# A change to a kernel

A Trainium2 kernel in Tile for eight cores. Each change is traced through the code before it is run; then its result is given, and at the end why.

## The inputs

From the reference program:

~~~python
kernel_name = 'mk_recurrent_d2_jaxref_r8_580015'
~~~

The reference program's inputs, by name, type and shape, before any split over the cores:

~~~text
L0_attn_x: bfloat16 [8, 512, 128]
L0_attn_Wq: bfloat16 [128, 1024]
L0_attn_Wk: bfloat16 [128, 1024]
L0_attn_Wv: bfloat16 [128, 1024]
L0_attn_pre_proj: bfloat16 [16, 16]
L0_attn_post_proj: bfloat16 [16, 16]
L0_attn_mem_k: bfloat16 [16, 16, 64]
L0_attn_mem_v: bfloat16 [16, 16, 64]
L0_attn_Wo: bfloat16 [1024, 128]
L0_attn_bo: bfloat16 [128]
L0_ffn_W1: bfloat16 [8, 128, 256]
L0_ffn_b1: bfloat16 [8, 256]
L0_ffn_W3: bfloat16 [8, 128, 256]
L0_ffn_b3: bfloat16 [8, 256]
L0_ffn_W2: bfloat16 [8, 256, 128]
L0_ffn_b2: bfloat16 [8, 128]
L0_ffn_Wg: bfloat16 [128, 8]
L0_ffn_bg: bfloat16 [8]
L0_ffn_Wf: bfloat16 [128, 128]
L0_ffn_bf: bfloat16 [128]
L1_attn_norm_w: bfloat16 [128]
L1_attn_norm_b: bfloat16 [128]
L1_attn_qkv_w: bfloat16 [384, 128]
L1_attn_qkv_b: bfloat16 [384]
L1_attn_proj_w: bfloat16 [128, 128]
L1_attn_proj_b: bfloat16 [128]
L1_ffn_Wr: bfloat16 [128, 8]
L1_ffn_W1: bfloat16 [8, 128, 512]
L1_ffn_b1: bfloat16 [8, 512]
L1_ffn_W2: bfloat16 [8, 512, 128]
L1_ffn_b2: bfloat16 [8, 128]
~~~

## The kernel

This version passes the check below. Parts that the changes do not touch are left out, as marked.

~~~python
import concourse.bass as bass
from concourse import mybir
F32 = mybir.dt.float32
F16 = mybir.dt.float16
BF = mybir.dt.bfloat16
ALU = mybir.AluOpType
ACT = mybir.ActivationFunctionType
AX = mybir.AxisListType
ALL = ("core_a", "core_b", "hbm")
SC = 1024.0
EPS = 1e-5
def input_shard_spec():
# ... lines 13 to 15 left out
def kernel(tc, ins, outs):
    nc = tc.nc
    ins = {k: v[:] for k, v in ins.items()}
    out = outs[0]
    pid = nc.scalar.partition_id()
    V, S, G, T = nc.vector, nc.scalar, nc.gpsimd, nc.tensor
    with tc.sbuf_pool(name="cst", bufs=1) as cst, tc.sbuf_pool(name="wrk", bufs=2) as wrk, tc.psum_pool(
        name="ps", bufs=1
    ) as ps, tc.manual_schedule():
        def big(dt=F32, n=512):
            return ps.tile([128, n], dt, name="big", tag="big", bufs=4)
        def pt(dt=F32, n=512):
            return ps.tile([128, n], dt, name="pt", tag="pt", bufs=3)
        def acc():
            return ps.tile([128, 512], F32, name="acc", tag="acc", bufs=1)
        def C(shape, dt, name, tag=None):
            return cst.tile(shape, dt, name=name, tag=tag or name)
        x_sb = C([128, 4, 128], BF, "x_sb")
        wqk = C([128, 2, 1024], BF, "wqk", "sh_qk")
        wq, wk = wqk[:, 0], wqk[:, 1]
        wv = C([128, 1024], BF, "wv")
        wo = C([128, 8, 128], BF, "wo")
        pre_o = C([16, 2], BF, "pre_o")
        postT_o = C([16, 2], BF, "postT_o")
        pf = C([16, 2, 16], BF, "pf")
        memkv = C([128, 2, 2, 64], BF, "memkv")
        wg = C([128, 8], BF, "wg")
        w13 = C([128, 2, 8, 256], BF, "w13", "sh_ct")
        w1, w3 = w13[:, 0], w13[:, 1]
        w2 = C([128, 16, 128], BF, "w2", "sh_d1")
        rows = C([64, 128], BF, "rows")
        brow = C([1, 128 * 3 + 8 + 384 + 1024], BF, "brow")
        o_bo, o_bf, o_pb, o_bg, o_qkv, o_b2 = 0, 128, 256, 384, 392, 776
        b2l0 = C([8, 128], BF, "b2l0")
        b1l1 = C([8, 512], BF, "b1l1")
        wf = C([128, 128], BF, "wf")
        qkvw = C([128, 3, 128], BF, "qkvw")
        projw = C([128, 128], BF, "projw")
        wr = C([128, 8], BF, "wr")
        w1b = C([128, 8, 512], BF, "w1b", "sh_w1b")
        w2b = C([128, 8, 4, 128], BF, "w2b")
# ... lines 57 to 82 stand in the diff
        ld(out=brow[:, o_bo : o_bo + 128], in_=ins["L0_attn_bo"].unsqueeze(0))
        ld(out=brow[:, o_bf : o_bf + 128], in_=ins["L0_ffn_bf"].unsqueeze(0))
        ld(out=wf[:], in_=ins["L0_ffn_Wf"])
        ld(out=qkvw[:], in_=ins["L1_attn_qkv_w"].rearrange("(r p) c -> p r c", p=128))
        ld(out=projw[:], in_=ins["L1_attn_proj_w"])
        ld(out=brow[:, o_pb : o_pb + 128], in_=ins["L1_attn_proj_b"].unsqueeze(0))
        ld(out=brow[:, o_qkv : o_qkv + 384], in_=ins["L1_attn_qkv_b"].unsqueeze(0))
        ld(out=wr[:], in_=ins["L1_ffn_Wr"])
        ld(out=brow[:, o_b2 : o_b2 + 1024], in_=ins["L1_ffn_b2"].rearrange("e c -> (e c)").unsqueeze(0))
        ld(out=b1l1[:], in_=ins["L1_ffn_b1"])
        ident = C([128, 128], F32, "ident")
        identb = C([128, 128], BF, "identb")
        identh = C([128, 128], F16, "identh")
        identk = C([128, 128], F16, "identk")
        cmask = C([128, 128], F16, "cmask")
        ones = C([128, 128], BF, "ones")
        ones32 = C([1, 128], F32, "ones32")
        ltri = C([128, 128], BF, "ltri")
        iota = C([128, 80], F32, "iota")
# ... lines 102 to 108 stand in the diff
        V.memset(mhalf[:], -0.5)
        G.memset(ident[:], 0.0)
        G.affine_select(
            out=ident[:], in_=ident[:], pattern=[[-1, 128]], compare_op=ALU.not_equal, fill=1.0, base=0, channel_multiplier=1
        )
        V.memset(ones[:], 1.0)
        V.memset(ones32[:], 1.0)
        V.memset(bd[:], 0.0)
# ... lines 117 to 122 stand in the diff
            return lambda: V.bn_aggr(dst, st[:])
        mv = C([128, 4, 2], F32, "mv")
        ag = [norm_stats(x_sb[:, b], mv[:, b]) for b in range(4)]
        for f in ag:
            f()
        rs = C([128, 4], F32, "rs")
        V.tensor_scalar(rs[:], mv[:, :, 1], EPS, None, op0=ALU.add)
        rstd = C([128, 4], F32, "rstd")
        G.tensor_tensor(rstd[:], rs[:], mhalf[:, 0:4], op=ALU.pow)
# ... lines 132 to 280 stand in the diff
        bvc = C([128, 1], F16, "bvc")
        pp2 = C([128, 2, 2, 16], F32, "pp2")
        kronk = C([128, 2, 16, 16], F32, "kronk")
        kronv = C([128, 2, 16, 16], F16, "kronv")
        tk = C([128, 2, 128], F32, "tk")
        zv = C([128, 2, 128], F16, "zv")
        rh = C([128, 16, 16], F16, "rh")
# ... lines 288 to 348 stand in the diff
        def y_one(k):
            p = big()
            r, o = k // 2, (k % 2) * 128
            mh, ml = every[:, r, o : o + 128], every[:, r, 256 + o : 384 + o]
            T.matmul(p[:], mh, xh[:], start=True, stop=False)
            T.matmul(p[:], mh, xl[:], start=False, stop=False)
            T.matmul(p[:], ml, xh[:], start=False, stop=True)
            S.copy(yh[:, k], p[:])
            V.tensor_tensor(yl[:, k], p[:], yh[:, k], op=ALU.subtract)
        def mem_d(b):
            p = pt()
            ib = slice(b * 128, b * 128 + 128)
            rhf, rlf = rh[:].rearrange("p k m -> p (k m)"), rl[:].rearrange("p k m -> p (k m)")
            T.matmul(p[:, 0:256], xh[:, ib], rhf, start=True, stop=False)
            T.matmul(p[:, 0:256], xh[:, ib], rlf, start=False, stop=False)
            T.matmul(p[:, 0:256], xl[:, ib], rhf, start=False, stop=True)
            cat[b] = wrk.tile([128, 16, 32], F32, name="cat", bufs=2)
            S.copy(cat[b][:, :, 8:24], p[:, 0:256].rearrange("p (k m) -> p k m", m=16))
        def u_quarter(jb, q):
            p = pt()
            T.matmul(p[:], xh[:, jb * 128 : jb * 128 + 128], every[:, 2 * q : 2 * q + 2, 512:768], start=True, stop=True)
            S.copy(u[:, jb, 4 * q : 4 * q + 4].rearrange("p h c -> p (h c)"), p[:])
        x1 = C([128, 4, 128], F32, "x1", "xn32")
# ... lines 372 to 377 left out
        CT = C([80, 8, 512], F16, "CT", "sh_ct")
        wr32 = C([128, 8], F32, "wr32")
        qkb32 = C([1, 256], F32, "qkb32")
        g0 = C([128, 4, 128], F32, "g0")
# ... lines 382 to 389 stand in the diff
            pv = p[:].rearrange("p (b c) -> p b c", b=4)
            S.activation(th[:], pv, ACT.Tanh, scale=0.5)
            yield
            V.scalar_tensor_tensor(g0[:], th[:], 1.0, pv, op0=ALU.add, op1=ALU.mult)
            yield
            t = pt(BF, 1024)
            T.transpose(t[:, 0:32], rows[32:64], identb[32:64, 32:64])
            for r in range(2):
                T.transpose(t[:, 128 + 128 * r : 256 + 128 * r], qkvw[:, r], identb[:])
            T.transpose(t[:, 384:512], projw[:], identb[:])
            yield
            S.copy(wqkT[:], t[:, 128:384])
            S.copy(projT[:], t[:, 384:512])
            V.tensor_copy(cols[:, 32:64], t[:, 0:32])
            G.tensor_copy(bvc[:], cols[:, 36:37])
            G.tensor_copy(wr32[:], wr[:])
            G.tensor_copy(qkb32[:], brow[:, o_qkv : o_qkv + 256])
            G.memset(ltri[:], 1.0)
            G.affine_select(
                out=ltri[:], in_=ltri[:], pattern=[[1, 128]], compare_op=ALU.is_gt, fill=0.0, base=0, channel_multiplier=-1
            )
            G.iota(iota[:], pattern=[[1, 80]], base=0, channel_multiplier=0, allow_small_or_imprecise_dtypes=True)
            G.tensor_copy(sel80[:], ident[0:8, 0:8].unsqueeze(2).to_broadcast([8, 8, 80]))
            yield
            for q in range(4):
                u_quarter(1, q)
                yield
        def u_bg(jb):
            for q in range(4):
                u_quarter(jb, q)
                yield
        def layer1_block(b, s_ps):
            bs = slice(b * 128, b * 128 + 128)
# ... lines 423 to 487 left out
            V.tensor_tensor(
                D1[:, b],
                po[:].unsqueeze(2).to_broadcast([128, 8, 80]),
                iota[:].unsqueeze(1).to_broadcast([128, 8, 80]),
                op=ALU.is_equal,
            )
            dp = wrk.tile([128, 8, 80], F16, name="dp")
            for q in range(4):
                yield
                G.tensor_tensor(
                    dp[:, 2 * q : 2 * q + 2],
                    D1[:, b, 2 * q : 2 * q + 2],
                    p1[:, 2 * q : 2 * q + 2].unsqueeze(2).to_broadcast([128, 2, 80]),
                    op=ALU.mult,
                )
            yield
            mt = pt(F16, 1024)
            for e in range(8):
                T.transpose(mt[0:80, e * 128 : e * 128 + 128], dp[:, e], identh[:])
            yield
# ... lines 508 to 520 stand in the diff
        dof = {}
        etile = {}
        plan = {}
        def at(step, phase, f):
            plan.setdefault((step, phase), []).append(f)
        def flush(step, phase):
# ... lines 527 to 588 stand in the diff
                    identh[:].unsqueeze(1).to_broadcast([128, k, 128]),
# ... lines 590 to 642 stand in the diff
            if b not in s_of:
                s_of[b] = acc()
                T.matmul(s_of[b][:, 0:128], ones[0:1, :], brow[:, o_bo : o_bo + 128], start=True, stop=False)
            f(s_of[b][:, 0:128], avcount[b] == avtotal[b] - 1)
            avcount[b] += 1
            if avcount[b] == avtotal[b]:
# ... lines 649 to 684 stand in the diff
        m = pt()
        for b in range(4):
            T.matmul(m[:, 0:128], qk[:, b, 0:128], qk[:, b, 128:256], start=(b == 0), stop=(b == 3))
        rsq = float(1.0 / (512.0**0.5))
        nm = C([128, 1], F32, "nm")
        V.tensor_reduce(nm[:], m[:, 0:128], axis=AX.X, op=ALU.max)
        V.tensor_scalar(nm[:], nm[:], -rsq, None, op0=ALU.mult)
        pe = C([128, 128], F32, "pe")
        psum_ = C([128, 1], F32, "psum_")
        S.activation(pe[:], m[:, 0:128], ACT.Exp, bias=nm[:], scale=rsq, accum_out=psum_[:])
        V.reciprocal(psum_[:], psum_[:])
        ph = C([128, 128], F16, "ph")
        V.tensor_scalar(ph[:], pe[:], psum_[:], None, op0=ALU.mult)
        m = pt()
        T.matmul(m[:, 0:128], ph[:], projT[:], start=True, stop=True)
        wp = C([128, 128], F16, "wp")
        S.copy(wp[:], m[:, 0:128])
# ... lines 702 to 709 left out
        for b in range(4):
            o = s1_ps[:, b * 128 : b * 128 + 128]
            bs = slice(b * 128, b * 128 + 128)
# ... lines 713 to 725 left out
        for k in range(4):
            for half in range(2):
                hp = big()
                T.matmul(hp[:, 0:320], b1l1[:, k * 128 : k * 128 + 128], se[:, 320 * half : 320 * half + 320], start=True, stop=True, skip_group_check=True)
                for e4 in range(4):
                    e = half * 4 + e4
                    T.matmul(
# ... lines 733 to 737 left out
                        skip_group_check=True,
# ... lines 739 to 744 left out
        for half in range(2):
            yp = yps[half]
            T.matmul(yp[0:80, :], ones[0:1, 0:80], brow[:, o_b2 + 512 * half : o_b2 + 512 * half + 512], start=True, stop=True, skip_group_check=True)
            for e4 in range(4):
                e = half * 4 + e4
                for k in range(4):
                    T.matmul(
# ... lines 752 to 756 left out
                        skip_group_check=True,
# ... lines 758 to 773 left out
        with tc.collective(replica_groups=[list(range(8))], shared_outs=[allx[:]], sems=1) as cc:
            (recv3,) = cc.sems
            cc.remote_dma_broadcast_einops(allx[:], x2[:], remote_sem=recv3, repeat="R p f -> S p R f")
            cc.wait_inc(recv3, 16, acquire=[allx[:]])
# ... lines 778 to 780 left out
~~~

## The check

Each version is built for the chip and then run in the instruction-level simulator with its race detector on. The run must end, and the outputs must be finite and agree with the reference within bounds. A version can fail by a data race, a semaphore race, a deadlock, NaN or inf, wrong values, a read of memory that it has not written, or a refusal by the build. The simulator fills memory that was never written with NaN and refuses most reads of bytes that still belong to an earlier tile. Tile gives a tile its slot at its first write; tiles of one tag take their slots in the order in which the code first writes them, while other ready work may be reordered; a deadlock over slots is found when the kernel is built. The race detector takes semaphore waits and drains, with what follows from them, as order. Queue order serves between TensorE's matmuls and transposes, except in the row-tile case below; on another engine it does not order a compute instruction's write after an earlier compute instruction's read, whatever the distance. It also counts as data races, when nothing orders them, two engines on one PSUM bank and 32-partition quadrant, reads included; two matmuls from different row tiles of one tiling mode into one bank and quadrant; and two Pool instructions in which different Q7 cores both read or both write the same 16 partitions, the cores being counted from each operand's start partition. A wait on an engine's compute instruction covers its earlier compute instructions. Most reads of SBUF or PSUM bytes last written under another tensor's name are refused, padding included.

## Change 1, to the kernel above

~~~diff
--- before.py
+++ after.py
@@ -57,26 +57,27 @@
         V.memset(rows[32:64], 0.0)
         ld = nc.sync.dma_start
         ld2 = nc.scalar.dma_start
+        lg_ = nc.gpsimd.dma_start
+        ld2(out=wk, in_=ins["L0_attn_Wk"])
         ld(out=x_sb[:], in_=ins["L0_attn_x"][0].rearrange("(b p) c -> p b c", p=128))
-        ld2(out=wk, in_=ins["L0_attn_Wk"])
         ld(out=wq, in_=ins["L0_attn_Wq"])
         ld2(out=pre_o[:], in_=ins["L0_attn_pre_proj"][:, bass.ds(pid * 2, 2)])
         ld2(out=postT_o[:], in_=ins["L0_attn_post_proj"][bass.ds(pid * 2, 2), :].rearrange("o k -> k o"))
+        ld(out=w1, in_=ins["L0_ffn_W1"].rearrange("e c h -> c e h"))
+        ld(out=rows[0:16], in_=ins["L0_ffn_b1"].rearrange("e (c p) -> (e c) p", p=128))
+        ld(out=rows[16:32], in_=ins["L0_ffn_b3"].rearrange("e (c p) -> (e c) p", p=128))
+        ld(out=w3, in_=ins["L0_ffn_W3"].rearrange("e c h -> c e h"))
+        ld(out=wg[:], in_=ins["L0_ffn_Wg"])
+        ld(out=brow[:, o_bg : o_bg + 8], in_=ins["L0_ffn_bg"].unsqueeze(0))
         ld(out=wv[:], in_=ins["L0_attn_Wv"])
         ld(out=wo[:], in_=ins["L0_attn_Wo"].rearrange("(c p) o -> p c o", p=128))
-        ld(out=wg[:], in_=ins["L0_ffn_Wg"])
-        ld(out=brow[:, o_bg : o_bg + 8], in_=ins["L0_ffn_bg"].unsqueeze(0))
-        ld(out=rows[0:16], in_=ins["L0_ffn_b1"].rearrange("e (c p) -> (e c) p", p=128))
-        ld(out=rows[16:32], in_=ins["L0_ffn_b3"].rearrange("e (c p) -> (e c) p", p=128))
-        ld(out=w1, in_=ins["L0_ffn_W1"].rearrange("e c h -> c e h"))
-        ld(out=w3, in_=ins["L0_ffn_W3"].rearrange("e c h -> c e h"))
+        ld(out=w2[:], in_=ins["L0_ffn_W2"].rearrange("e (k p) o -> p (e k) o", p=128))
         ld(out=b2l0[:], in_=ins["L0_ffn_b2"])
         for x, nm in enumerate(("L0_attn_mem_k", "L0_attn_mem_v")):
             for two in range(2):
                 ld(out=memkv[:, x, two], in_=ins[nm].rearrange("(c two) m d -> two c m d", two=2)[two])
         ld(out=pf[:, 0], in_=ins["L0_attn_pre_proj"])
         ld(out=pf[:, 1], in_=ins["L0_attn_post_proj"])
-        ld(out=w2[:], in_=ins["L0_ffn_W2"].rearrange("e (k p) o -> p (e k) o", p=128))
         ld(out=rows[32:33], in_=ins["L1_attn_norm_w"].unsqueeze(0))
         ld(out=rows[33:34], in_=ins["L1_attn_norm_b"].unsqueeze(0))
         ld(out=rows[34:37], in_=ins["L1_attn_qkv_b"].rearrange("(r p) -> r p", p=128))
@@ -102,7 +103,6 @@
         mhalf = C([128, 8], F32, "mhalf")
         sel64 = C([16, 16, 64], BF, "sel64")
         sel16 = C([16, 16, 16], BF, "sel16")
-        sel128 = C([8, 8, 128], F16, "sel128")
         sel80 = C([8, 8, 80], BF, "sel80")
         mask16 = C([128, 16], F32, "mask16")
         bd = C([128, 2, 8, 2, 16], BF, "bd")
@@ -117,6 +117,8 @@
         V.tensor_copy(identb[:], ident[:])
         V.tensor_copy(sel64[:], ident[0:16, 0:16].unsqueeze(2).to_broadcast([16, 16, 64]))
         S.preload_act_table(ACT.Exp)
+        G.tensor_copy(sel16[:], ident[0:16, 0:16].unsqueeze(2).to_broadcast([16, 16, 16]))
+        G.tensor_copy(identh[:], ident[:])
         def norm_stats(src, dst):
             st = wrk.tile([128, 6], F32, name="bnst", bufs=4)
             V.bn_stats(st[:], src)
@@ -132,149 +134,34 @@
         tk_ = pt(BF, 1024)
         for c in range(8):
             T.transpose(tk_[:, c * 128 : (c + 1) * 128], wk[:, c * 128 : (c + 1) * 128], identb[:])
-        tq_ = big(BF, 1024)
+        tq_ = pt(BF, 1024)
         for c in range(8):
             T.transpose(tq_[:, c * 128 : (c + 1) * 128], wq[:, c * 128 : (c + 1) * 128], identb[:])
         wqT = C([128, 8, 128], F32, "wqT")
         S.copy(wqT[:], tq_[:, 0:1024].rearrange("p (c a) -> p c a", a=128))
-        m = acc()
-        for c in range(8):
-            T.matmul(m[:, c * 2 : c * 2 + 2], sel64[:, 2 * c : 2 * c + 2].rearrange("p a b -> p (a b)"), pre_o[:], start=True, stop=True)
-            T.matmul(m[:, 16 + c * 2 : 18 + c * 2], sel64[:, 2 * c : 2 * c + 2].rearrange("p a b -> p (a b)"), postT_o[:], start=True, stop=True)
-        preP = C([128, 8, 2], F32, "preP")
-        V.tensor_scalar(preP[:], m[:, 0:16].rearrange("p (c o) -> p c o", o=2), SC * 0.125, None, op0=ALU.mult)
-        postP = C([128, 8, 2], F32, "postP")
-        V.tensor_copy(postP[:], m[:, 16:32].rearrange("p (c o) -> p c o", o=2))
-        wks = C([128, 8, 2, 128], F32, "wks", "sh_w1b")
+        V.tensor_reduce(mask16[:], ident[:].rearrange("p (g m) -> p m g", m=16), axis=AX.X, op=ALU.add)
         xn32 = C([128, 4, 128], F32, "xn32")
-        for c0 in range(0, 8, 4):
-            sl = slice(c0, c0 + 4)
-            V.tensor_tensor(
-                wks[:, sl],
-                tk_[:, c0 * 128 : c0 * 128 + 512].rearrange("p (c a) -> p c a", a=128).unsqueeze(2).to_broadcast([128, 4, 2, 128]),
-                preP[:, sl].unsqueeze(3).to_broadcast([128, 4, 2, 128]),
-                op=ALU.mult,
-            )
-            for b in range(c0 // 2, c0 // 2 + 2):
-                V.tensor_scalar(
-                    xn32[:, b], x_sb[:, b], mv[:, b, 0:1], rstd[:, b : b + 1], op0=ALU.subtract, op1=ALU.mult
-                )
+        for b in range(4):
+            V.tensor_scalar(xn32[:, b], x_sb[:, b], mv[:, b, 0:1], rstd[:, b : b + 1], op0=ALU.subtract, op1=ALU.mult)
         xh = C([128, 512], F16, "xh")
         xl = C([128, 512], F16, "xl")
-        mp = big()
-        for c in range(8):
-            T.matmul(mp[:, 0:256], wqT[:, c], wks[:, c].rearrange("p o b -> p (o b)"), start=(c == 0), stop=(c == 7))
-            if c == 3:
-                p = big()
-                for b in range(4):
-                    T.transpose(p[:, b * 128 : (b + 1) * 128], xn32[:, b], ident[:])
-                S.copy(xh[:], p[:, 0:512])
-                V.tensor_tensor(xl[:], p[:, 0:512], xh[:], op=ALU.subtract)
-        wos = C([128, 8, 2, 128], F16, "wos", "sh_ht")
-        for c0 in range(0, 8, 4):
-            sl = slice(c0, c0 + 4)
-            G.tensor_tensor(
-                wos[:, sl],
-                wo[:, sl].unsqueeze(2).to_broadcast([128, 4, 2, 128]),
-                postP[:, sl].unsqueeze(3).to_broadcast([128, 4, 2, 128]),
-                op=ALU.mult,
-            )
-        wvT = C([128, 8, 128], BF, "wvT")
-        tv_ = pt(BF, 1024)
-        for c in range(8):
-            T.transpose(tv_[:, c * 128 : (c + 1) * 128], wv[:, c * 128 : (c + 1) * 128], identb[:])
-        S.copy(wvT[:], tv_[:].rearrange("p (c a) -> p c a", a=128))
-        mine = C([128, 768], F16, "mine")
-        every = C([128, 8, 768], F16, "every", "sh_ev")
-        S.copy(mine[:, 0:256], mp[:, 0:256])
-        V.tensor_tensor(mine[:, 256:512], mp[:, 0:256], mine[:, 0:256], op=ALU.subtract)
-        p = pt()
-        for c in range(8):
-            T.matmul(p[:, 0:256], wvT[:, c], wos[:, c].rearrange("p o b -> p (o b)"), start=(c == 0), stop=(c == 7))
-        V.tensor_copy(mine[:, 512:768], p[:, 0:256])
+        p = big()
+        for b in range(4):
+            T.transpose(p[:, b * 128 : (b + 1) * 128], xn32[:, b], ident[:])
+        S.copy(xh[:], p[:])
+        V.tensor_tensor(xl[:], p[:], xh[:], op=ALU.subtract)
         G.memset(cmask[:], 0.0)
         G.affine_select(
             out=cmask[:], in_=cmask[:], pattern=[[-1, 128]], compare_op=ALU.is_ge, fill=-60000.0, base=0, channel_multiplier=1
         )
-        with tc.collective(replica_groups=[list(range(8))], shared_outs=[every[:]], sems=1) as cc:
-            (recv,) = cc.sems
-            cc.remote_dma_broadcast_einops(every[:], mine[:], remote_sem=recv, repeat="R p f -> S p R f")
-            V.tensor_copy(sel128[:], ident[0:8, 0:8].unsqueeze(2).to_broadcast([8, 8, 128]))
-            V.tensor_copy(identh[:], ident[:])
-            V.tensor_scalar(identk[:], ident[:], 1024.0, None, op0=ALU.mult)
-            V.tensor_copy(sel16[:], ident[0:16, 0:16].unsqueeze(2).to_broadcast([16, 16, 16]))
-            V.tensor_reduce(mask16[:], ident[:].rearrange("p (g m) -> p m g", m=16), axis=AX.X, op=ALU.add)
-            cols = C([128, 64], F32, "cols")
-            m = acc()
-            for b in range(4):
-                o = m[:, b * 8 : b * 8 + 8]
-                bs = slice(b * 128, b * 128 + 128)
-                T.matmul(o, xh[:, bs], wg[:], start=True, stop=False)
-                T.matmul(o, xl[:, bs], wg[:], start=False, stop=False)
-                T.matmul(o, ones[0:1, :], brow[:, o_bg : o_bg + 8], start=False, stop=True)
-            t = pt(BF, 1024)
-            T.transpose(t[:, 0:32], rows[0:32], identb[0:32, 0:32])
-            V.tensor_copy(cols[:, 0:32], t[:, 0:32])
-            lg = C([128, 4, 8], F32, "lg")
-            V.tensor_copy(lg[:], m[:, 0:32].rearrange("p (b e) -> p b e", e=8))
-            w0 = C([128, 4, 8], F32, "w0")
-            gmx = C([128, 4, 8], F32, "gmx")
-            gex = C([128, 4, 8], F32, "gex")
-            gsm = C([128, 4], F32, "gsm")
-            gse = C([128, 4, 8], F32, "gse")
-            for b in range(4):
-                V.max(gmx[:, b], lg[:, b])
-            V.tensor_tensor(gex[:], lg[:], gmx[:, :, 0:1].to_broadcast([128, 4, 8]), op=ALU.subtract)
-            S.activation(gex[:], gex[:], ACT.Exp)
-            V.tensor_tensor(gse[:], lg[:], gmx[:, :, 1:2].to_broadcast([128, 4, 8]), op=ALU.is_ge)
-            V.tensor_reduce(gsm[:], gex[:], axis=AX.X, op=ALU.add)
-            V.tensor_tensor(gse[:], gex[:], gse[:], op=ALU.mult)
-            V.reciprocal(gsm[:], gsm[:])
-            V.tensor_tensor(w0[:], gse[:], gsm[:].unsqueeze(2).to_broadcast([128, 4, 8]), op=ALU.mult)
-            m = acc()
-            for b in range(4):
-                T.transpose(m[0:8, b * 128 : b * 128 + 128], w0[:, b], ident[:])
-            wT = C([8, 512], F16, "wT")
-            V.tensor_copy(wT[:], m[0:8, :])
-            mx_ps = acc()
-            hws = []
-            def ffn_w2(i):
-                T.matmul(mx_ps[:], w2[:, i], hws[i][:], start=False, stop=(i == 15))
-            T.matmul(mx_ps[:], b2l0[:], wT[:], start=True, stop=False)
-            wb = None
-            pend = None
-            for i in range(16):
-                e, k = i // 2, i % 2
-                hp, hp3 = big(), big()
-                T.matmul(hp[:], w1[:, e, k * 128 : k * 128 + 128], xh[:], start=True, stop=True)
-                T.matmul(hp3[:], w3[:, e, k * 128 : k * 128 + 128], xh[:], start=True, stop=True)
-                if k == 0:
-                    wb_ps = pt()
-                    T.matmul(wb_ps[:], sel128[:, e], wT[:], start=True, stop=True)
-                if i >= 3:
-                    ffn_w2(i - 3)
-                t1 = wrk.tile([128, 512], F32, name="t1", bufs=2)
-                S.activation(t1[:], hp[:], ACT.Identity, bias=cols[:, i : i + 1])
-                if pend is not None:
-                    pend()
-                V.scalar_tensor_tensor(t1[:], hp3[:], cols[:, 16 + i : 17 + i], t1[:], op0=ALU.add, op1=ALU.mult)
-                if k == 0:
-                    wb = wrk.tile([128, 512], F16, name="wb", bufs=3)
-                    V.tensor_copy(wb[:], wb_ps[:])
-                def pend(t1=t1, wb=wb):
-                    hs = wrk.tile([128, 512], F16, name="hs", bufs=3)
-                    S.activation(hs[:], t1[:], ACT.Silu)
-                    hw = wrk.tile([128, 512], F16, name="hw", bufs=3)
-                    G.tensor_tensor(hw[:], hs[:], wb[:], op=ALU.mult)
-                    hws.append(hw)
-            pend()
-            for i in range(13, 16):
-                ffn_w2(i)
-            cc.wait_inc(recv, 16, acquire=[every[:]])
-        ld(out=w1b[:], in_=ins["L1_ffn_W1"].rearrange("e c h -> c e h"))
-        for e in range(8):
-            ld(out=w2b[:, e], in_=ins["L1_ffn_W2"][e].rearrange("(k p) o -> p k o", p=128))
-        mxT = C([128, 512], F16, "mxT")
+        cols = C([128, 64], F32, "cols")
+        preP = C([128, 8, 2], F32, "preP")
+        postP = C([128, 8, 2], F32, "postP")
+        wks = C([128, 8, 2, 128], F32, "wks", "sh_w1b")
+        wos = C([128, 8, 2, 128], F16, "wos", "sh_ht")
+        wvT = C([128, 8, 128], BF, "wvT")
+        mine = C([128, 768], F16, "mine")
+        every = C([128, 8, 768], F16, "every", "sh_ev")
         ppF = C([16, 2, 16], BF, "ppF")
         wqkT = C([128, 256], F32, "wqkT")
         projT = C([128, 128], BF, "projT")
@@ -288,61 +175,197 @@
         rl = C([128, 16, 16], F16, "rl")
         vm = C([128, 2, 128], F16, "vm")
         wqTb = C([128, 8, 128], BF, "wqTb")
-        G.tensor_copy(wqTb[:], wqT[:])
+        mixed = C([128, 4, 128], F32, "mixed")
+        mixT = C([128, 512], F16, "mixT")
+        w0 = C([128, 4, 8], F32, "w0")
+        wT = C([8, 512], F16, "wT")
+        def gates():
+            m = pt()
+            for b in range(4):
+                o = m[:, b * 8 : b * 8 + 8]
+                bs = slice(b * 128, b * 128 + 128)
+                T.matmul(o, xh[:, bs], wg[:], start=True, stop=False)
+                T.matmul(o, xl[:, bs], wg[:], start=False, stop=False)
+                T.matmul(o, ones[0:1, :], brow[:, o_bg : o_bg + 8], start=False, stop=True)
+            lg = C([128, 4, 8], F32, "lg")
+            V.tensor_copy(lg[:], m[:, 0:32].rearrange("p (b e) -> p b e", e=8))
+            gmx = C([128, 4, 8], F32, "gmx")
+            gex = C([128, 4, 8], F32, "gex")
+            gsm = C([128, 4], F32, "gsm")
+            gse = C([128, 4, 8], F32, "gse")
+            for b in range(4):
+                V.max(gmx[:, b], lg[:, b])
+            G.tensor_tensor(gex[:], lg[:], gmx[:, :, 0:1].to_broadcast([128, 4, 8]), op=ALU.subtract)
+            S.activation(gex[:], gex[:], ACT.Exp)
+            yield
+            V.tensor_tensor(gse[:], lg[:], gmx[:, :, 1:2].to_broadcast([128, 4, 8]), op=ALU.is_ge)
+            V.tensor_reduce(gsm[:], gex[:], axis=AX.X, op=ALU.add)
+            G.tensor_tensor(gse[:], gex[:], gse[:], op=ALU.mult)
+            yield
+            V.reciprocal(gsm[:], gsm[:])
+            G.tensor_tensor(w0[:], gse[:], gsm[:].unsqueeze(2).to_broadcast([128, 4, 8]), op=ALU.mult)
+            yield
+            m = pt()
+            for b in range(4):
+                T.transpose(m[0:8, b * 128 : b * 128 + 128], w0[:, b], ident[:])
+            V.tensor_copy(wT[:], m[0:8, :])
+            yield
+            m = pt()
+            for b in range(4):
+                T.matmul(m[:, b * 128 : b * 128 + 128], wT[:, b * 128 : b * 128 + 128], b2l0[:], start=True, stop=True)
+            S.copy(mixed[:].rearrange("p b o -> p (b o)"), m[:])
+        def fold():
+            mp = acc()
+            m = big()
+            for c in range(8):
+                sl = sel64[:, 2 * c : 2 * c + 2].rearrange("p a b -> p (a b)")
+                T.matmul(m[:, c * 2 : c * 2 + 2], sl, pre_o[:], start=True, stop=True)
+                T.matmul(m[:, 16 + c * 2 : 18 + c * 2], sl, postT_o[:], start=True, stop=True)
+            V.tensor_scalar(preP[:], m[:, 0:16].rearrange("p (c o) -> p c o", o=2), SC * 0.125, None, op0=ALU.mult)
+            V.tensor_copy(postP[:], m[:, 16:32].rearrange("p (c o) -> p c o", o=2))
+            yield
+            for c0 in (0, 4):
+                sl = slice(c0, c0 + 4)
+                V.tensor_tensor(
+                    wks[:, sl],
+                    tk_[:, c0 * 128 : c0 * 128 + 512].rearrange("p (c a) -> p c a", a=128).unsqueeze(2).to_broadcast([128, 4, 2, 128]),
+                    preP[:, sl].unsqueeze(3).to_broadcast([128, 4, 2, 128]),
+                    op=ALU.mult,
+                )
+                G.tensor_tensor(
+                    wos[:, sl],
+                    wo[:, sl].unsqueeze(2).to_broadcast([128, 4, 2, 128]),
+                    postP[:, sl].unsqueeze(3).to_broadcast([128, 4, 2, 128]),
+                    op=ALU.mult,
+                )
+                yield
+                for c in range(c0, c0 + 4):
+                    T.matmul(mp[:, 0:256], wqT[:, c], wks[:, c].rearrange("p o b -> p (o b)"), start=(c == 0), stop=(c == 7))
+            tv_ = pt(BF, 1024)
+            for c in range(8):
+                T.transpose(tv_[:, c * 128 : (c + 1) * 128], wv[:, c * 128 : (c + 1) * 128], identb[:])
+            yield
+            S.copy(wvT[:], tv_[:].rearrange("p (c a) -> p c a", a=128))
+            S.copy(mine[:, 0:256], mp[:, 0:256])
+            yield
+            V.tensor_tensor(mine[:, 256:512], mp[:, 0:256], mine[:, 0:256], op=ALU.subtract)
+            p = pt()
+            for c in range(8):
+                T.matmul(p[:, 0:256], wvT[:, c], wos[:, c].rearrange("p o b -> p (o b)"), start=(c == 0), stop=(c == 7))
+            yield
+            V.tensor_copy(mine[:, 512:768], p[:, 0:256])
+            cc.remote_dma_broadcast_einops(every[:], mine[:], remote_sem=recv, repeat="R p f -> S p R f")
+        def memory():
+            G.tensor_copy(wqTb[:], wqT[:])
+            t = pt(BF, 1024)
+            T.transpose(t[:, 0:128], memkv[:, 0].rearrange("p t d -> p (t d)"), identb[:])
+            T.transpose(t[:, 128:256], memkv[:, 1].rearrange("p t d -> p (t d)"), identb[:])
+            T.transpose(t[0:16, 768:784], pf[:, 1], identb[0:16, 0:16])
+            yield
+            G.tensor_copy(ppF[:, 0], pf[:, 0])
+            V.tensor_copy(ppF[:, 1], t[0:16, 768:784])
+            for w in range(2):
+                V.tensor_copy(
+                    bd[64 * w : 64 * w + 64, :, :, w],
+                    t[64 * w : 64 * w + 64, 0:256].rearrange("p (x c m) -> p x c m", x=2, m=16),
+                )
+            yield
+            m = pt()
+            for w in range(2):
+                for g in range(2):
+                    T.matmul(
+                        m[:, 32 * w + 16 * g : 32 * w + 16 * g + 16],
+                        sel16[:, 8 * g : 8 * g + 8].rearrange("p a b -> p (a b)"),
+                        ppF[:, w],
+                        start=True,
+                        stop=True,
+                    )
+            p = pt()
+            for c in range(8):
+                o = 32 * (c % 4)
+                oc = (c // 4) * 128
+                T.matmul(p[o : o + 32, oc : oc + 128], bd[:, 0, c].rearrange("p t m -> p (t m)"), wqTb[:, c], start=True, stop=True, tile_position=(0, o))
+                T.matmul(p[o : o + 32, 256 + oc : 384 + oc], bd[:, 1, c].rearrange("p t m -> p (t m)"), wo[:, c], start=True, stop=True, tile_position=(0, o))
+            yield
+            V.tensor_scalar(pp2[:, 0], m[:, 0:32].rearrange("p (g k) -> p g k", g=2), SC * 0.125, None, op0=ALU.mult)
+            V.tensor_copy(pp2[:, 1], m[:, 32:64].rearrange("p (g k) -> p g k", g=2))
+            S.copy(tk[:], p[:, 0:256].rearrange("p (g a) -> p g a", g=2))
+            S.copy(zv[:], p[:, 256:512].rearrange("p (g a) -> p g a", g=2))
+            yield
+            for g in range(2):
+                for w, kr in enumerate((kronk, kronv)):
+                    G.tensor_tensor(
+                        kr[:, g],
+                        pp2[:, w, g].unsqueeze(2).to_broadcast([128, 16, 16]),
+                        mask16[:].unsqueeze(1).to_broadcast([128, 16, 16]),
+                        op=ALU.mult,
+                    )
+                yield
+            yield
+            p = pt()
+            for g in range(2):
+                T.matmul(p[:, 0:256], tk[:, g], kronk[:, g].rearrange("p k m -> p (k m)"), start=(g == 0), stop=(g == 1))
+            for q in range(2):
+                for g in range(2):
+                    T.matmul(p[:, 256 + q * 128 : 384 + q * 128], kronv[:, g, 8 * q : 8 * q + 8].rearrange("p k m -> p (k m)"), zv[:, g], start=(g == 0), stop=(g == 1))
+            yield
+            S.copy(rh[:].rearrange("p k m -> p (k m)"), p[:, 0:256])
+            S.copy(vm[:], p[:, 256:512].rearrange("p (g a) -> p g a", g=2))
+            V.tensor_tensor(rl[:].rearrange("p k m -> p (k m)"), p[:, 0:256], rh[:].rearrange("p k m -> p (k m)"), op=ALU.subtract)
+        bg = []
+        def run_bg(k):
+            for gen in list(bg[:k]):
+                try:
+                    next(gen)
+                except StopIteration:
+                    bg.remove(gen)
         t = pt(BF, 1024)
-        T.transpose(t[:, 0:128], memkv[:, 0].rearrange("p t d -> p (t d)"), identb[:])
-        T.transpose(t[:, 128:256], memkv[:, 1].rearrange("p t d -> p (t d)"), identb[:])
-        T.transpose(t[0:16, 768:784], pf[:, 1], identb[0:16, 0:16])
-        V.tensor_copy(ppF[:, 0], pf[:, 0])
-        V.tensor_copy(ppF[:, 1], t[0:16, 768:784])
-        for w in range(2):
-            V.tensor_copy(
-                bd[64 * w : 64 * w + 64, :, :, w],
-                t[64 * w : 64 * w + 64, 0:256].rearrange("p (x c m) -> p x c m", x=2, m=16),
-            )
-        S.copy(mxT[:], mx_ps[:])
-        m = acc()
-        for w in range(2):
-            for g in range(2):
-                T.matmul(
-                    m[:, 32 * w + 16 * g : 32 * w + 16 * g + 16],
-                    sel16[:, 8 * g : 8 * g + 8].rearrange("p a b -> p (a b)"),
-                    ppF[:, w],
-                    start=True,
-                    stop=True,
-                )
-        V.tensor_copy(pp2[:], m[:, 0:64].rearrange("p (w g k) -> p w g k", w=2, g=2))
-        for g in range(2):
-            V.scalar_tensor_tensor(
-                kronk[:, g],
-                pp2[:, 0, g].unsqueeze(2).to_broadcast([128, 16, 16]),
-                SC * 0.125,
-                mask16[:].unsqueeze(1).to_broadcast([128, 16, 16]),
-                op0=ALU.mult,
-                op1=ALU.mult,
-            )
-            V.tensor_tensor(
-                kronv[:, g],
-                pp2[:, 1, g].unsqueeze(2).to_broadcast([128, 16, 16]),
-                mask16[:].unsqueeze(1).to_broadcast([128, 16, 16]),
-                op=ALU.mult,
-            )
-        p = pt()
-        for c in range(8):
-            o = 32 * (c % 4)
-            T.matmul(p[o : o + 32, (c // 4) * 128 : (c // 4) * 128 + 128], bd[:, 0, c].rearrange("p t m -> p (t m)"), wqTb[:, c], start=True, stop=True, tile_position=(0, o))
-            T.matmul(p[o : o + 32, 256 + (c // 4) * 128 : 384 + (c // 4) * 128], bd[:, 1, c].rearrange("p t m -> p (t m)"), wo[:, c], start=True, stop=True, tile_position=(0, o))
-        S.copy(tk[:], p[:, 0:256].rearrange("p (g a) -> p g a", g=2))
-        S.copy(zv[:], p[:, 256:512].rearrange("p (g a) -> p g a", g=2))
-        p = pt()
-        for g in range(2):
-            T.matmul(p[:, 0:256], tk[:, g], kronk[:, g].rearrange("p k m -> p (k m)"), start=(g == 0), stop=(g == 1))
-        for q in range(2):
-            for g in range(2):
-                T.matmul(p[:, 256 + q * 128 : 384 + q * 128], kronv[:, g, 8 * q : 8 * q + 8].rearrange("p k m -> p (k m)"), zv[:, g], start=(g == 0), stop=(g == 1))
-        S.copy(rh[:].rearrange("p k m -> p (k m)"), p[:, 0:256])
-        S.copy(vm[:], p[:, 256:512].rearrange("p (g a) -> p g a", g=2))
-        V.tensor_tensor(rl[:].rearrange("p k m -> p (k m)"), p[:, 0:256], rh[:].rearrange("p k m -> p (k m)"), op=ALU.subtract)
+        T.transpose(t[:, 0:32], rows[0:32], identb[0:32, 0:32])
+        V.tensor_copy(cols[:, 0:32], t[:, 0:32])
+        with tc.collective(replica_groups=[list(range(8))], shared_outs=[every[:]], sems=1) as cc:
+            (recv,) = cc.sems
+            bg = [gates(), fold()]
+            hs = {}
+            t1s = {}
+            def ffn_silu(i):
+                hs[i] = wrk.tile([128, 512], F16, name="hs", bufs=4)
+                S.activation(hs[i][:], t1s[i][:], ACT.Silu)
+            def ffn_out(e):
+                y = pt()
+                for b in range(4):
+                    bs = slice(b * 128, b * 128 + 128)
+                    for k in range(2):
+                        T.matmul(y[:, bs], hs[2 * e + k][:, bs], w2[:, 2 * e + k], start=(k == 0), stop=(k == 1))
+                for b in range(4):
+                    V.scalar_tensor_tensor(
+                        mixed[:, b], y[:, b * 128 : b * 128 + 128], w0[:, b, e : e + 1], mixed[:, b], op0=ALU.mult, op1=ALU.add
+                    )
+            run_bg(2)
+            for i in range(16):
+                e, k = i // 2, i % 2
+                hp, hp3 = big(), big()
+                T.matmul(hp[:], w1[:, e, k * 128 : k * 128 + 128], xh[:], start=True, stop=True)
+                T.matmul(hp3[:], w3[:, e, k * 128 : k * 128 + 128], xh[:], start=True, stop=True)
+                t1 = t1s[i] = wrk.tile([128, 512], F32, name="t1", bufs=3)
+                S.activation(t1[:], hp[:], ACT.Identity, bias=cols[:, i : i + 1])
+                if i >= 1:
+                    ffn_silu(i - 1)
+                V.scalar_tensor_tensor(t1[:], hp3[:], cols[:, 16 + i : 17 + i], t1[:], op0=ALU.add, op1=ALU.mult)
+                if i >= 5 and i % 2:
+                    ffn_out((i - 5) // 2)
+                if i == 4:
+                    bg.append(memory())
+                run_bg(2)
+            ffn_silu(15)
+            for e in (6, 7):
+                ffn_out(e)
+            while bg:
+                run_bg(2)
+            cc.wait_inc(recv, 16, acquire=[every[:]])
+        V.tensor_scalar(identk[:], ident[:], 1024.0, None, op0=ALU.mult)
+        ld(out=w1b[:], in_=ins["L1_ffn_W1"].rearrange("e c h -> c e h"))
+        for e in range(8):
+            ld(out=w2b[:, e], in_=ins["L1_ffn_W2"][e].rearrange("(k p) o -> p k o", p=128))
         yh = C([128, 16, 512], F16, "yh")
         yl = C([128, 16, 512], F16, "yl")
         u = C([128, 4, 16, 128], F16, "u")
@@ -382,8 +405,13 @@
         def setup_bg():
             p = pt()
             for b in range(4):
+                T.transpose(p[:, b * 128 : b * 128 + 128], mixed[:, b], ident[:])
+            S.copy(mixT[:], p[:])
+            yield
+            p = pt()
+            for b in range(4):
                 o = p[:, b * 128 : b * 128 + 128]
-                T.matmul(o, mxT[:, b * 128 : b * 128 + 128], wf[:], start=True, stop=False)
+                T.matmul(o, mixT[:, b * 128 : b * 128 + 128], wf[:], start=True, stop=False)
                 T.matmul(o, ones[0:1, :], brow[:, o_bf : o_bf + 128], start=False, stop=True)
             yield
             th = C([128, 4, 128], F32, "th0")
@@ -508,13 +536,11 @@
             for q in range(2):
                 S.copy(CT[:, 4 * q : 4 * q + 4, bs], mt[0:80, 512 * q : 512 * q + 512].rearrange("p (e t) -> p e t", e=4))
                 yield
-        units = [(b, h) for b in range(4) for h in range(16)]
-        NU = len(units)
         PER = (4, 2, 1, 1)
-        AHEAD = 3
+        steps = [(b, h) for b in range(4) for h in range(0, 16, PER[b])]
+        NS = len(steps)
         cat = {}
-        bg = [setup_bg(), u_bg(2), u_bg(3)]
-        dtile = {}
+        bg.extend([setup_bg(), u_bg(2), u_bg(3)])
         atile = {}
         s_of = {}
         amt = {}
@@ -527,62 +553,71 @@
             for f in plan.pop((step, phase), []):
                 f()
         def emit_d(n):
-            b, h = units[n]
+            b, h0 = steps[n]
             W = 128 * (b + 1)
             ib = slice(b * 128, b * 128 + 128)
-            if h % PER[b] == 0:
-                dtile[b] = big()
-            dt_ = dtile[b]
-            base = W * (h % PER[b])
-            d = dof[n] = dt_[:, base : base + W]
-            T.matmul(d, yh[:, h, ib], xh[:, 0:W], start=True, stop=False, skip_group_check=True)
-            T.matmul(d, yh[:, h, ib], xl[:, 0:W], start=False, stop=False, skip_group_check=True)
-            T.matmul(d, yl[:, h, ib], xh[:, 0:W], start=False, stop=False, skip_group_check=True)
-            T.matmul(dt_[:, base + b * 128 : base + W], identk[:], cmask[:], start=False, stop=True, skip_group_check=True)
-            V.max(cat[b][:, h, 0:8], d)
+            dt_ = dof[n] = big()
+            for i in range(PER[b]):
+                d = dt_[:, i * W : i * W + W]
+                h = h0 + i
+                T.matmul(d, yh[:, h, ib], xh[:, 0:W], start=True, stop=False, skip_group_check=True)
+                T.matmul(d, yh[:, h, ib], xl[:, 0:W], start=False, stop=False, skip_group_check=True)
+                T.matmul(d, yl[:, h, ib], xh[:, 0:W], start=False, stop=False, skip_group_check=True)
+                T.matmul(dt_[:, i * W + b * 128 : i * W + W], identk[:], cmask[:], start=False, stop=True, skip_group_check=True)
+            for i in range(PER[b]):
+                V.max(cat[b][:, h0 + i, 0:8], dt_[:, i * W : i * W + W])
         def emit_top(n):
-            b, h = units[n]
+            b, h0 = steps[n]
             W = 128 * (b + 1)
+            P = PER[b]
             ct = cat[b]
-            V.max(ct[:, h, 24:32], ct[:, h, 0:24])
-            nb_ = wrk.tile([128, 1], F32, name="nb_", bufs=6)
-            G.tensor_scalar(nb_[:], ct[:, h, 24:25], -1.0 / SC, None, op0=ALU.mult)
+            for h in range(h0, h0 + P):
+                V.max(ct[:, h, 24:32], ct[:, h, 0:24])
+            nb_ = wrk.tile([128, P], F32, name=f"nb{P}", bufs=4)
+            G.tensor_scalar(nb_[:], ct[:, h0 : h0 + P, 24], -1.0 / SC, None, op0=ALU.mult)
             def exp():
                 e16 = etile[n] = wrk.tile([128, 512], F16, name="e16", bufs=3)
-                S.activation(e16[:, 0:W], dof[n], ACT.Exp, bias=nb_[:], scale=1.0 / SC)
+                for i in range(P):
+                    S.activation(e16[:, i * W : i * W + W], dof[n][:, i * W : i * W + W], ACT.Exp, bias=nb_[:, i : i + 1], scale=1.0 / SC)
             at(n + 1, "exp", exp)
             at(n + 2, "mask", lambda: emit_mask(n))
-            if n % 4 == 3:
-                emit_group(n // 4, n)
+            if (h0 + P) % 4 == 0:
+                emit_group(n)
         def emit_mask(n):
-            b, h = units[n]
+            b, h0 = steps[n]
             W = 128 * (b + 1)
-            if n % 4 == 0:
-                atile[n // 4] = wrk.tile([128, 4, 512], F16, name="A", bufs=3)
-            V.scalar_tensor_tensor(
-                atile[n // 4][:, n % 4, 0:W], dof[n], cat[b][:, h, 31:32], etile[n][:, 0:W], op0=ALU.is_ge, op1=ALU.mult
-            )
-        def emit_group(g, n0):
-            b, h = units[4 * g]
+            if h0 % 4 == 0:
+                atile[b, h0 // 4] = wrk.tile([128, 4, 512], F16, name="A", bufs=3)
+            A = atile[b, h0 // 4]
+            for i in range(PER[b]):
+                V.scalar_tensor_tensor(
+                    A[:, h0 % 4 + i, 0:W],
+                    dof[n][:, i * W : i * W + W],
+                    cat[b][:, h0 + i, 31:32],
+                    etile[n][:, i * W : i * W + W],
+                    op0=ALU.is_ge,
+                    op1=ALU.mult,
+                )
+        def emit_group(n0):
+            b = steps[n0][0]
+            per = PER[b]
+            h = steps[n0][1] + per - 4
             ct = cat[b][:, h : h + 4]
-            te = wrk.tile([128, 4, 24], F32, name="te", bufs=2)
-            den = wrk.tile([128, 4], F32, name="den", bufs=3)
+            te = wrk.tile([128, 4, 24], F32, name="te", bufs=5)
+            den = wrk.tile([128, 4], F32, name="den", bufs=6)
             dg = wrk.tile([128, 4, 128], F16, name="dg", bufs=3)
-            mk = wrk.tile([128, 4, 16], F32, name="mk", bufs=2)
+            mk = wrk.tile([128, 4, 16], F32, name="mk", bufs=5)
             if h % 8 == 0:
-                amt[g // 2] = wrk.tile([128, 8, 16], F16, name="am", bufs=2)
-            am = amt[g // 2]
+                amt[b, h // 8] = wrk.tile([128, 8, 16], F16, name="am", bufs=4)
+            am = amt[b, h // 8]
             hh = h % 8
             G.tensor_tensor(te[:], ct[:, :, 8:32], ct[:, :, 24:25].to_broadcast([128, 4, 24]), op=ALU.subtract)
             at(n0 + 1, "exp", lambda: S.activation(te[:], te[:], ACT.Exp, scale=1.0 / SC))
             at(n0 + 2, "v0", lambda: V.tensor_reduce(den[:], te[:, :, 16:24], axis=AX.X, op=ALU.add))
             at(n0 + 2, "v1", lambda: V.reciprocal(den[:], den[:]))
-            at(
-                n0 + 3,
-                "v0",
-                lambda: V.tensor_tensor(mk[:], ct[:, :, 8:24], ct[:, :, 31:32].to_broadcast([128, 4, 16]), op=ALU.is_ge),
-            )
-            per = PER[b]
+            def late():
+                V.tensor_tensor(mk[:], ct[:, :, 8:24], ct[:, :, 31:32].to_broadcast([128, 4, 16]), op=ALU.is_ge)
+            at(n0 + 2, "v0", late)
             def dgs(i, k):
                 G.tensor_tensor(
                     dg[:, i : i + k],
@@ -590,53 +625,49 @@
                     den[:, i : i + k].unsqueeze(2).to_broadcast([128, k, 128]),
                     op=ALU.mult,
                 )
-            k = min(per, 2)
-            for i in range(0, 4, k):
-                at(n0 + 2 + i // k, "g", lambda i=i: dgs(i, k))
-            at(n0 + 4, "g", lambda: G.tensor_tensor(mk[:], mk[:], te[:, :, 0:16], op=ALU.mult))
-            at(
-                n0 + 5,
-                "g",
-                lambda: G.tensor_tensor(am[:, hh : hh + 4], mk[:], den[:].unsqueeze(2).to_broadcast([128, 4, 16]), op=ALU.mult),
-            )
+            def am1():
+                G.tensor_tensor(mk[:], mk[:], te[:, :, 0:16], op=ALU.mult)
+            def am2():
+                G.tensor_tensor(am[:, hh : hh + 4], mk[:], den[:].unsqueeze(2).to_broadcast([128, 4, 16]), op=ALU.mult)
             for i in range(0, 4, per):
-                step = n0 + (4 if per == 4 else 3 + i // per)
-                at(step, "t", lambda i=i, step=step: emit_t(g, list(range(i, i + per)), dg, step))
+                at(n0 + 3 + i // per, "g", lambda i=i: dgs(i, per))
+                at(n0 + 4 + i // per, "t", lambda i=i: emit_t(b, h, i, dg, n0 + 4 + i // per))
+            at(n0 + 3 + (b >= 2), "g", am1)
+            at(n0 + 3 + 2 * (b >= 2), "g", am2)
             if h % 8 == 4:
-                at(n0 + 6, "t", lambda: emit_mem(g, am, n0 + 6))
-        def emit_mem(g, am, step):
-            b, h = units[4 * g]
+                sm = n0 + 5 + 2 * (b >= 2)
+                at(sm, "t", lambda: emit_mem(b, h, am, sm))
+        def emit_mem(b, h, am, step):
             p = pt(F16, 1024)
             T.transpose(p[:, 0:128], am[:].rearrange("p h m -> p (h m)"), identh[:])
             amT = wrk.tile([128, 128], F16, name="amT")
             S.copy(amT[:], p[:, 0:128])
             def av(sp, last):
                 T.matmul(sp, amT[:], vm[:, h // 8], start=False, stop=last)
-            at(step + 2, "av", lambda: emit_av(b, av))
-        def emit_t(g, heads, dg, step):
-            b, h = units[4 * g]
+            at(step + 1 + (b >= 2), "av", lambda: emit_av(b, av))
+        def emit_t(b, h, i0, dg, step):
             W = 128 * (b + 1)
-            A = atile[g]
+            A = atile[b, h // 4]
             p = pt()
-            for i, h4 in enumerate(heads):
+            P = PER[b]
+            for i in range(P):
                 for jb in range(b + 1):
                     o = i * W + jb * 128
-                    T.matmul(p[:, o : o + 128], A[:, h4, jb * 128 : 128 + jb * 128], dg[:, h4], start=True, stop=True)
+                    T.matmul(p[:, o : o + 128], A[:, i0 + i, jb * 128 : 128 + jb * 128], dg[:, i0 + i], start=True, stop=True)
             aT = wrk.tile([128, 512], F16, name="aT", bufs=4)
-            n_ = W * len(heads)
-            S.copy(aT[:, 0:n_], p[:, 0:n_])
+            S.copy(aT[:, 0 : W * P], p[:, 0 : W * P])
             def av(sp, last):
-                for i, h4 in enumerate(heads):
+                for i in range(P):
                     for jb in range(b + 1):
                         o = i * W + jb * 128
                         T.matmul(
                             sp,
                             aT[:, o : o + 128],
-                            u[:, jb, h + h4],
+                            u[:, jb, h + i0 + i],
                             start=False,
-                            stop=(last and i == len(heads) - 1 and jb == b),
+                            stop=(last and i == P - 1 and jb == b),
                         )
-            at(step + 2, "av", lambda: emit_av(b, av))
+            at(step + 1 + (b >= 2), "av", lambda: emit_av(b, av))
         avcount = {b: 0 for b in range(4)}
         avtotal = {b: 16 // PER[b] + 2 for b in range(4)}
         def emit_av(b, f):
@@ -649,36 +680,33 @@
                 l1 = layer1_block(b, s_of[b][:, 0:128])
                 next(l1)
                 bg.append(l1)
-        def run_bg(k):
-            for gen in list(bg[:k]):
-                try:
-                    next(gen)
-                except StopIteration:
-                    bg.remove(gen)
         mem_d(0)
-        for k in range(AHEAD):
+        for k in range(4):
             y_one(k)
         for q in range(4):
             u_quarter(0, q)
         n = 0
-        while n < NU or plan:
+        while n < NS or plan:
             flush(n, "v0")
-            if n < NU:
-                b, h = units[n]
-                if b == 0 and h + AHEAD < 16:
-                    y_one(h + AHEAD)
-                if h == 12 and b < 3:
+            if n < NS:
+                b, h = steps[n]
+                emit_d(n)
+                if b < 3 and h == 16 - max(4, PER[b]):
                     mem_d(b + 1)
-                emit_d(n)
             flush(n, "t")
             flush(n, "exp")
+            flush(n, "g")
             flush(n, "mask")
-            if n < NU:
+            if n < NS:
                 emit_top(n)
+                if b == 0:
+                    for k in range(h + 4, min(h + 8, 16)):
+                        y_one(k)
             flush(n, "v1")
-            flush(n, "g")
             flush(n, "av")
-            run_bg(1 if n < 24 else 2)
+            b = steps[min(n, NS - 1)][0]
+            for _ in range((3, 2, 1, 1)[b]):
+                run_bg(1 if b < 2 else 2)
             n += 1
         while bg:
             run_bg(len(bg))
~~~

### Trace

1. Hunks in order.
- Loads: reordered, `lg_` added; tiles unchanged.
- `sel128` removed; `sel16` and `identh` move to Pool.
- `tq_` goes from tag "big" to "pt". The straight-line fold, FFN gates and memory setup become generators `gates`, `fold`, `memory`. `hs` goes from 3 to 4 buffers, `t1` from 2 to 3; `mixed` and `mixT` replace `mxT`, `hw` and `wb`.
- `setup_bg` gets one segment that transposes `mixed`.
- The attention loop goes from 64 units to `steps` of `PER[b]` heads; phases move; `te`, `mk`, `den`, `am`, `nb` get new buffer counts.
- `run_bg` moves up; its call counts change.

2. Names and loads. `sel128`, `mxT`, `hws` and `mx_ps` have no remaining printed reader; the left-out lines are not judged. `identh` and `sel16` are written before the generators read them. `identk` is written after the collective and before `emit_d`. `rows[0:32]` is loaded before its transpose. `ident[0:16, 0:16]` feeds `sel16` from partition 0, as does its output, so no core mapping shifts. Closed.

3. Pool operands. `gex`, `gse`, `w0`, `wos`, `kronk`, `kronv`, `ppF`, `te`, `nb` read `lg`, `gmx`, `postP`, `pp2`, `mask16`, `pf`, `cat`: all SBUF. The Trainium skill (PSUM) says Pool cannot touch PSUM; no new Pool line does. On Vector, `ffn_out` takes `y` from PSUM and `mixed` from SBUF, so one PSUM tensor input only. All these Pool operands begin at partition 0. Closed.

4. Slots of tag "pt" (three) up to the FFN. `tk_`, `tq_` and the `rows` tile come first. The first `run_bg(2)` opens `m` in `gates` while `tk_` is still unread. Would it need the slot of `tk_`? The allocator takes from a free pool, and `tq_` is freed by `S.copy(wqT[:], ...)`, the rows tile by Vector's `cols` copy. At i=0 the first half of `wks` reads `tk_`; at i=1 the second half, which frees it. i=2: `gates` `m` and `tv_`. i=3: `m` for `mixed`, freed by the Scalar copy; `tv_` freed by the `wvT` copy. No cycle.

5. i=4: `fold` leaves `p` open, and `memory` opens `t`. i=5: `ffn_out(0)` needs `y`, a third slot; the i=3 tiles have been freed by Scalar copies issued earlier. Later in i=5 `V.tensor_copy(mine[:, 512:768], ...)` frees `p` and the `bd` copies free `t`. i=6: `memory` opens `m` and `p`. i=7: `y` is the third; then both are read. i=11: one `p`, read at i=12. Never above three at once.

6. `hs`, four buffers. At i=5 `ffn_silu(4)` creates the fifth tile before `ffn_out(0)`, which is what frees `hs[0]`. Does this close a cycle? Silu(4) on Scalar waits for TensorE's `ffn_out(0)`. That needs `hs[0]` and `hs[1]`, written by earlier Scalar instructions, `w2`, and a pt slot freed by Scalar work of i=3 (step 5). The TensorE work before it, `hp` of i=5, needs big slots freed by Identity(3) and Vector's i=3 product. Nothing there follows Silu(4) on Scalar. Other ready work may be scheduled past the blocked write if it sits on another engine, so `ffn_out(0)` goes and frees two slots. hs[5] fits at once; hs[6] waits likewise on `ffn_out(1)`. At i=15 hs[14] waits for `ffn_out(5)`, which reads 10 and 11; hs[15] takes the second slot. It costs a stall, and no cycle is seen.

7. `t1`: at trip i the tile i-3 was last read by Silu(i-3), issued in trip i-2. `big`: hp and hp3 take two per trip and are freed in that trip by Scalar and Vector; `fold`'s `m` is freed inside its segment. `mp` is the only "acc" tile until `s_of`. Closed.

8. FFN values. `y[tok, o]` is hs[2e], hs[2e+1] times w2 rows 2e, 2e+1, with start at k=0 and stop at k=1. Each start clears the bank's written bits, but the previous block's group is finished, and the data remain. `mixed` is seeded at i=3 with gate times b2, and first added to at i=5; `w0` is complete at i=1. `setup_bg` transposes it into `mixT[:, b*128...]`, the layout `mxT` had. `SC * 0.125` moved from `kronk` into `pp2[:, 0]`, so it is applied once. Equal values.

9. Collective. `mine` is filled in `fold` at i=3, 4 and 5, then broadcast; the drain `while bg` ends before `cc.wait_inc(recv, 16, ...)`. One send per core and one wait on `recv`, as earlier. Nothing reads `every` before that wait. Closed.

10. Attention steps. NS = 4+8+16+16 = 44, and W*P is 512, 512, 384, 512: one bank. Within `emit_d` each head's group ends before the next start. Masked add via `cmask` lands on columns whose bits that head just set. `dof[n]` lives until mask at n+2, so three big slots during `emit_d`; `y_one` follows the mask, with two live scores and two free slots. k=4..7 are written at n=0 and read at n=1. Step 3's range is empty.

11. Phase order for a group ending at n0: te at n0, exp n0+1, den and mk n0+2, dg from n0+3, `emit_t` from n0+4. Masks end at n0+2. am1 and am2 run at n0+3 (or +4, +5 for b≥2), and `emit_mem` at n0+5 (+7). Every read follows its write in the code.

12. Buffers there. For b=3, A is first written at n0-1 and last read at n0+7, when the group two later first writes; "t" precedes "mask", so three suffice. b=1: n0+1 to n0+5, next at +2 and +4, the same. dg with 3, te and mk with 5, den with 6 cover spans of at most five steps. cat[2] is made at n=10, cat[0] last read at step 5.

13. Accumulator handover. b=0's last av is at step 9, b=1's first at 10; 17 against 21; 36 against 37. avtotal = 16/P + 2 matches the calls (4+2 at b=0). How early `layer1_block` reads `s_ps` stands in left-out lines; not judged.

14. `u` before use: steps 0–3 give 12 advances; `setup_bg` needs 11 including its end, so u[1] is written by step 3 and read first at step 10. u[2] and u[3] take ten more advances and are written by step 8.

15. Space per partition: removed 2048 (`sel128`) + 1024 (`mxT`) + 3072 (`wb`) + 3072 (`hw`) = 9216 bytes. Added 2048+1024 (`mixed`, `mixT`), 1024 (`hs`), 2048 (`t1`), 1152, 768, 512, 96, about 192 = about 8864. No growth. PSUM stays 4+3+1 banks.

16. Forecast. No fault was met. The riskiest new access is the Silu write of hs[4], which asks for a slot before the code that frees it; it is closed by `T.matmul(y[:, bs], hs[2 * e + k][:, bs], ...)`, which depends on nothing behind that Silu. The remaining risk is a build-time slot deadlock there, or pt tiles held in the unprinted part of layer 1. A pass is expected.

Verdict before the run: it passes the check (chance of passing: 79 in 100).

### Result

The version passed the check.

## Why change 1 passed

A near version deadlocked:

~~~text
concourse.bass_interp.DeadlockException: Deadlock detected!
Tile te_931 (needed by I-936, InstTensorTensor from kernel.py::614) is waiting for a slot of tag 'te' (without tag= or offset=, a tile's tag is its name) of pool 'wrk' (bufs=2); all of that tag's slots are held by te_766, te_846.
If the tiles on a line above must be live at the same time, raise bufs= for their tag or give some of them another tag.
Core 0, ins I-1005, InstActivation from kernel.py::615 deadlocked waiting for instruction I-936, InstTensorTensor from kernel.py::614 to complete in instruction I-1005
[cut]
~~~

From that version to this one:

~~~diff
--- before.py
+++ after.py
@@ -604,10 +604,10 @@
             h = steps[n0][1] + per - 4
             ct = cat[b][:, h : h + 4]
-            te = wrk.tile([128, 4, 24], F32, name="te", bufs=2)
-            den = wrk.tile([128, 4], F32, name="den", bufs=3)
+            te = wrk.tile([128, 4, 24], F32, name="te", bufs=5)
+            den = wrk.tile([128, 4], F32, name="den", bufs=6)
             dg = wrk.tile([128, 4, 128], F16, name="dg", bufs=3)
-            mk = wrk.tile([128, 4, 16], F32, name="mk", bufs=2)
+            mk = wrk.tile([128, 4, 16], F32, name="mk", bufs=5)
             if h % 8 == 0:
-                amt[b, h // 8] = wrk.tile([128, 8, 16], F16, name="am", bufs=2)
+                amt[b, h // 8] = wrk.tile([128, 8, 16], F16, name="am", bufs=4)
             am = amt[b, h // 8]
             hh = h % 8
~~~

The tightest place is `emit_group` during block 0, where `PER = (4, 2, 1, 1)` ends a group on every step.

`te` gets its slot when Pool subtracts at step n0. Its last reader is `am1`, also on Pool, in phase "g" of step n0+3. The groups of steps 0, 1 and 2 are therefore all live before `flush(n, "g")` of step 3 issues the first release. Three slots are needed, and `name="te", bufs=5` supplies them.

The near version differs only in buffer counts and has `bufs=2` for `te`. Its message matches: te_931, a Pool subtract (I-936), waits while te_766 and te_846 hold both slots, likely groups 2, 0 and 1. The release of te_766 is a Pool product written behind I-936. I-1005, the `Exp` on the third tile, waits for I-936.

The kernel before the change passed with two because its groups were four steps apart: one tile's last reader came at n0+4, when the next was first written. The other raised counts have room: by the printed phases `den` and `mk` have at most two live, `am` two (not run separately).

The rule that a tile takes its slot at first write comes from the task's check; the message shows its effect.

On a chip. No chip run of this version is shown, and a pass in the simulator leaves that open.

The trace in hindsight. The forecast was right. Step 12 decides it: its bound of "spans of at most five steps" covers `te` with five slots. It is loose, since block 0 needs only three at once, and it does not show that two would fail; it gives no count for `am`. The last step named `hs` as the riskiest access, but the near version's fault lay in `te`. Step 6 leans on "Other ready work may be scheduled past", which holds here because the release sits on TensorE while the blocked write sits on Scalar. The pass settles the doubts left on slots and on the unprinted part of layer 1 in steps 13 and 16, for the build and simulator.

To carry over. When a software pipeline's step is coarsened so that groups start more often, recount for each tag how many tiles are first written before the oldest one's last reader is issued, above all when both sit on the same engine.
